# A change to a kernel

A Trainium2 kernel in raw Bass. Each change is traced through the code before it is run; then its result is given, and at the end why.

## The inputs

From the reference program:

~~~python
kernel_name = 'mk_flamingo_gated_d1_seqx_r8_5054a7'
~~~

The reference program's inputs, by name, type and shape:

~~~text
x: float32 [8, 128, 512]
ctx_4096: float32 [8, 128, 512]
mask_BxSxS2_bk0: bool [8, 128, 128]
g_xattn: float32 [1]
g_ffn: float32 [1]
L0_xattn_position_bias: float32 [32, 128, 128]
L0_xattn_ln_weight: float32 [512]
L0_xattn_w_q: float32 [4096, 512]
L0_xattn_w_k: float32 [4096, 512]
L0_xattn_w_v: float32 [4096, 512]
L0_xattn_w_out: float32 [512, 4096]
L0_ffn_router_w: float32 [512, 16]
L0_ffn_router_b: float32 [16]
L0_ffn_router_bias: float32 [16]
L0_ffn_ew1: float32 [16, 512, 128]
L0_ffn_eb1: float32 [16, 128]
L0_ffn_ew2: float32 [16, 512, 128]
L0_ffn_eb2: float32 [16, 128]
L0_ffn_ew3: float32 [16, 128, 512]
L0_ffn_eb3: float32 [16, 512]
L0_ffn_sw1: float32 [512, 256]
L0_ffn_sb1: float32 [256]
L0_ffn_sw2: float32 [512, 256]
L0_ffn_sb2: float32 [256]
L0_ffn_sw3: float32 [256, 512]
L0_ffn_sb3: float32 [512]
~~~

## The kernel

This version passes the check below. Parts that the changes do not touch are left out, as marked.

~~~python
from contextlib import ExitStack
import concourse.bass as bass
from concourse import mybir
F32 = mybir.dt.float32
F32R = mybir.dt.float32r
I32 = mybir.dt.int32
U8 = mybir.dt.uint8
ALU = mybir.AluOpType
ACT = mybir.ActivationFunctionType
AX = mybir.AxisListType
P = 128
B = 8
D = 512
C = D // P
T = B * P
H = 32
G = 4
NG = H // G
HALF = T // 2
BH = B // 2
E = 16
EG = 4
EM = E // EG
SH = 2
TOP = 2
NB = (TOP * T + E * (P - 1)) // P
NS = NB + 1
assert NS == H
POOL_ADDS = 7
GP = 32
W12 = 2 * C * P
EPS = 1e-5
BIG = 1e30
def need(eng, sem, count):
    if not isinstance(count, int) or count > 0:
        eng.wait_ge(sem, count)
def build(nc, x, ctxT, mask, gains, pbias, lnw, wqk, wv, wo, sw12, sw3, ew12, eb12, ew3, rw, rb, b3, out):
    with ExitStack() as stack:
        base = (nc.sbuf_base + 63) // 64 * 64
        top = [0]
        def place(name, shape, dtype, at=None):
            size = 1
            for n in shape[1:]:
                size *= n
            size = (size * (1 if dtype == U8 else 4) + 31) // 32 * 32
            if at is None:
                at, top[0] = top[0], top[0] + size
            return nc.alloc_sbuf_tensor_at(name, shape, dtype, offset=base + at)
        def room(size):
            at, top[0] = top[0], top[0] + size
            return at
        at_ctx_hi, at_ctx_lo = room(C * T * 4), room(C * T * 4)
        ctx_hi = place("ctx_hi", [P, C, T], F32R, at_ctx_hi)
        ctx_lo = place("ctx_lo", [P, C, T], F32R, at_ctx_lo)
        ctx_raw = place("ctx_raw", [P, C, T], F32, at_ctx_lo)
        at_wqk = room(4 * W12 * 4)
        wqk_hi = place("wqk_hi", [P, 2, 2, C, P], F32R, at_wqk)
        wqk_lo = place("wqk_lo", [P, 2, 2, C, P], F32R, at_wqk + 2 * W12 * 4)
        wqk_raw = place("wqk_raw", [P, 2, 2, C, P], F32, at_wqk + 2 * W12 * 4)
        at_wv = room(2 * C * D * 4)
        wv_hi = place("wv_hi", [P, C, D], F32R, at_wv)
        wv_lo = place("wv_lo", [P, C, D], F32R, at_wv + C * D * 4)
        wv_raw = place("wv_raw", [P, C, D], F32, at_wv + C * D * 4)
        at_xT = room(2 * C * T * 4)
        xT_hi = place("xT_hi", [P, C, T], F32R, at_xT)
        xT_lo = place("xT_lo", [P, C, T], F32R, at_xT + C * T * 4)
        acc = place("acc", [P, B, D], F32)
        at_wo = room(2 * G * D * 4)
        wo_hi = place("wo_hi", [P, G, D], F32R, at_wo)
        wo_lo = place("wo_lo", [P, G, D], F32R, at_wo + G * D * 4)
        wo_raw = place("wo_raw", [P, G, D], F32, at_wo + G * D * 4)
        at_v = room(B * G * P * 4)
        v_s = place("v_s", [P, B, G * P], F32, at_v)
        at_attn = room(2 * G * T * 4)
        attn_hi = place("attn_hi", [P, G, T], F32R, at_attn)
        attn_lo = place("attn_lo", [P, G, T], F32R, at_attn + G * T * 4)
        at_qk = room(2 * T * 4)
        qT = place("qT", [P, T], F32, at_qk)
        kT = place("kT", [P, T], F32, at_qk + T * 4)
        at_s = room(T * 4)
# ... lines 81 to 105 left out
        before = place("before", [P, P], F32)
# ... lines 107 to 140 left out
        def two(name, cols):
            at, cursor[0] = cursor[0], cursor[0] + 2 * cols * 4
            return [place(f"{name}{n}", [P, cols], F32, at + n * cols * 4) for n in range(2)]
# ... lines 144 to 148 left out
        assert cursor[0] <= at_attn + (2 * SH + 2) * T * 4
        y_pick = place("y_pick", [P, TOP, B, D], F32, at_ctx_hi)
        cursor = [at_wo]
        def small(name, shape, dtype=F32):
            size = 4
            for n in shape[1:]:
                size *= n
            at, cursor[0] = cursor[0], cursor[0] + (size + 31) // 32 * 32
            return place(name, shape, dtype, at)
# ... lines 158 to 173 left out
        gate_raw = small("gate_raw", [P, TOP, B])
        gate_f = small("gate_f", [P, TOP, B])
        block_no_i = small("block_no_i", [1, NS], I32)
        block_no = small("block_no", [1, NS])
# ... lines 178 to 185 left out
        def bank(name):
            return stack.enter_context(nc.psum_tensor(name, [P, D], F32))
# ... lines 188 to 193 left out
        ps_x = ps_turn + ps_score + ps_attn + ps_turn
        ps_x2 = ps_turn * (B // 2)
        ps_h1 = [ps_job[0], ps_attn[0]]
        ps_h2 = [ps_job[1], ps_attn[1]]
        x_slots = nc.dram_tensor("x_slots", (NS * P, D), F32, kind="Internal").ap()
        y_slots = nc.dram_tensor("y_slots", (NS * P, D), F32, kind="Internal").ap()
        x_slot_blocks = x_slots.rearrange("(b p) d -> b p d", p=P)
        y_slot_blocks = y_slots.rearrange("(b p) d -> b p d", p=P)
        def sem(name):
            return stack.enter_context(nc.semaphore(name))
# ... lines 204 to 245 left out
        xbT_psum, xbT_sbuf, hb_psum, hb_biased, silu_b_done, hb_gated, hbT_psum, hbT_sbuf, yb_psum, yb_sbuf = map(
            sem, ("xbT_psum", "xbT_sbuf", "hb_psum", "hb_biased", "silu_b_done", "hb_gated", "hbT_psum",
                  "hbT_sbuf", "yb_psum", "yb_sbuf"))
        gate_raw_ready, stores_known, gate_ready, y_scaled, first_added = map(
            sem, ("gate_raw_ready", "stores_known", "gate_ready", "y_scaled", "first_added"))
        b3_hi_done, b3_split, gates_hi_done = map(sem, ("b3_hi_done", "b3_split", "gates_hi_done"))
        final_ready, stored = sem("final_ready"), sem("stored")
        dve_chain = sem("dve_chain")
        block = stack.enter_context(nc.Block())
        def pair_loop(eng, step):
            step(0, 0, -1)
            step(1, 1, 0)
            step(2, 0, 0)
            with eng.Fori(1, NB // 2 - 2) as pair:
                step(2 * pair + 1, 1, pair)
                step(2 * pair + 2, 0, pair)
            for b in range(NB - 4, NB):
                step(b, b % 2, (b - 1) // 2)
        @block.sync
        def _(sp):
# ... lines 266 to 268 left out
            for t in range(B):
                sp.dma_start(acc[:, t], x[t]).then_inc(x_in[t], 16)
            sp.dma_start(wqk_raw[:, 0], wqk[0]).then_inc(wqk_in[0], 16)
            def load_step(g, j, first):
# ... lines 273 to 306 left out
            def load_x(b, k):
                sp.dma_start(xb[k][:], x_slot_blocks[b]).then_inc(xb_in[k], 16)
            def owner_of(b):
                return sp.value_load(owner[0:1, bass.ds(b, 1)], min_val=0, max_val=E - 1)
            def load_bias(e, k):
                sp.dma_start(bias_b[k][:], eb12[e].partition_broadcast(P)).then_inc(bias_b_in[k], 16)
            def store_y(b, k):
                sp.wait_ge(yb_sbuf, b + 1)
                sp.dma_start(y_slot_blocks[b], y_out[k][:]).then_inc(y_stored[k], 16)
            def block_step(b, k, pair):
                static = isinstance(b, int)
                if not (static and b + 1 >= NB):
                    e = owner_of(b + 1)
                    need(sp, hb_biased, b)
                    load_bias(e, 1 - k)
                if not (static and b + 4 >= NB):
                    sp.wait_ge(xbT_psum, b + 3)
                    load_x(b + 4, k)
                if not (static and b == 0):
                    store_y(b - 1, 1 - k)
            sp.wait_ge(h_psum, 4 * SH)
            def load_w3(n):
                some = slice(n * E // 4, (n + 1) * E // 4)
                sp.dma_start(w3_s[:, some], ew3[some].rearrange("e p d -> p e d")).then_inc(ew3_in, 16)
# ... lines 331 to 345 left out
            for t in range(B):
                sp.wait_ge(final_ready, t + 1)
                sp.dma_start(out[t], y_pick[:, 1, t]).then_inc(stored, 16)
            sp.wait_ge(stored, 16 * B)
        @block.gpsimd
        def _(pool):
# ... lines 352 to 363 left out
            def to_minus_half(dst, src, count):
                pool.wait_ge(var_ready, count)
                nc.gpsimd.tensor_tensor(dst, src, minus_half[:, 0:src.shape[1]], ALU.pow).then_inc(rstd_ready, 1)
            to_minus_half(rstd[:], rstd[:], 1)
            to_minus_half(rms[:], rms[:], 2)
            def bias_step(g, j, first):
                i = G * g + j
                if first and j == 0:
                    pool.wait_ge(mask_done, 1)
                pool.wait_ge(pos_in[j % 2], 16 * (2 * g + j // 2 + 1))
                need(pool, score_biased, 2 * i)
                nc.gpsimd.tensor_tensor(score_bias[:], mask_bias[:],
                                        pos_bias[:, j % 2].unsqueeze(1).broadcast_to([P, B, P]),
                                        ALU.add).then_inc(bias_ready, 1)
# ... lines 378 to 380 left out
                for j in range(G):
                    bias_step(g, j, False)
            for t in range(B):
                to_minus_half(rstd[:, t:t + 1], rstd[:, t:t + 1], 3 + t)
                pool.wait_ge(rstd_ready, 3 + t)
                nc.gpsimd.tensor_tensor(shift[:, t:t + 1], neg_mean[:, t:t + 1], rstd[:, t:t + 1],
                                        ALU.mult).then_inc(shift_ready, 1)
            pool.wait_ge(o_psum, B * NG)
            nc.gpsimd.iota(rank_i[:], pattern=[[0, B], [-1, E]], base=E, channel_multiplier=0).then_inc(rank_done, 1)
            nc.gpsimd.iota(block_no_i[:], pattern=[[1, NS]], base=0, channel_multiplier=0).then_inc(rank_done, 1)
            nc.gpsimd.memset(gates[:, 0:1, :], 1.0).then_inc(rank_done, 1)
            nc.gpsimd.memset(gates3[:], 0.0).then_inc(rank_done, 1)
            nc.gpsimd.iota(round_up_i[:], pattern=[[-1, 2]], base=1, channel_multiplier=0).then_inc(rank_done, 1)
            for n in range(2):
                nc.gpsimd.memset(scan[n][:, 0:E // 2], 0.0).then_inc(rank_done, 1)
            nc.gpsimd.memset(cum[:, 0, :], 0.0).then_inc(rank_done, 1)
            for padded in (masks_before, sums[0], sums[1]):
                nc.gpsimd.memset(padded[:, 0:B], 0.0).then_inc(rank_done, 1)
            pool.wait_ge(xn_ready, 2 * B)
            pool.wait_ge(cleared, 2 * 16 * NS)
            for n in range(TOP):
                pool.wait_ge(slots_ready, n + 1)
                for t in range(B):
                    nc.gpsimd.indirect_dma_start(
                        out=x_slots, out_offset=bass.IndirectOffsetOnAxis(ap=slot_i[n][:, t:t + 1], axis=0),
                        in_=x2n[:, t], in_offset=None, bounds_check=NB * P - 1, oob_is_err=False).then_inc(scattered, 16)
            pool.wait_ge(shared_added, B)
            pool.wait_ge(gate_raw_ready, 1)
            pool.wait_ge(stores_known, 1)
            stores = [pool.value_load(stores_i[0:1, k:k + 1], min_val=P, max_val=16 * NB) for k in range(2)]
            for k in range(2):
                pool.wait_ge(y_stored[k], stores[k])
            nc.gpsimd.tensor_tensor(gate_f[:].rearrange("p n t -> p (n t)"), gate_raw[:].rearrange("p n t -> p (n t)"),
                                    gain[:, 1:2].broadcast_to([P, TOP * B]), ALU.mult).then_inc(gate_ready, 1)
            def pick_up(t):
                for n in range(TOP):
                    nc.gpsimd.indirect_dma_start(
                        out=y_pick[:, n, t], out_offset=None, in_=y_slots,
                        in_offset=bass.IndirectOffsetOnAxis(ap=slot_i[n][:, t:t + 1], axis=0),
                        bounds_check=NB * P - 1, oob_is_err=False).then_inc(y_pick_in[t], 16)
            def add_first(t):
                pool.wait_ge(y_pick_in[t], 16 * TOP)
                nc.gpsimd.tensor_tensor(y_pick[:, 0, t], y_pick[:, 0, t], gate_f[:, 0, t:t + 1].broadcast_to([P, D]),
                                        ALU.mult).then_inc(y_scaled, 1)
                pool.wait_ge(y_scaled, t + 1)
                nc.gpsimd.tensor_tensor(acc[:, t], acc[:, t], y_pick[:, 0, t], ALU.add).then_inc(first_added, 1)
            pool.wait_ge(gate_ready, 1)
            for t in range(B):
                pick_up(t)
                if t >= 2:
                    add_first(t - 2)
            add_first(POOL_ADDS - 1)
        @block.tensor
        def _(pe):
            def three(psum, pairs, closed=True):
                n = len(pairs)
                for k, (l_hi, l_lo, r_hi, r_lo) in enumerate(pairs):
                    nc.tensor.matmul(psum, l_lo, r_hi, start=(k == 0), stop=False)
                    nc.tensor.matmul(psum, l_hi, r_lo, start=False, stop=False)
                    last = nc.tensor.matmul(psum, l_hi, r_hi, start=False, stop=(closed and k == n - 1))
                return last
            def cols(t, w=P):
                return slice(t * w, (t + 1) * w)
            def turn_tokens(src, t, psum):
                for c in range(C):
                    last = nc.tensor.transpose(psum[t][:, cols(c)], src[:, t, cols(c)], ident[:])
                last.then_inc(xT_psum, 1)
            def project_qk(g, j, which, half):
                hi, lo = (xT_hi, xT_lo) if which == 0 else (ctx_hi, ctx_lo)
                tok = cols(half, HALF)
                three(ps_job[half][:], [(wqk_hi[:, j % 2, which, c], wqk_lo[:, j % 2, which, c],
                                         hi[:, c, tok], lo[:, c, tok]) for c in range(C)]).then_inc(qk_psum, 1)
            def project_v(t):
                three(ps_job[t % 2][:], [(ctx_hi[:, c, cols(t)], ctx_lo[:, c, cols(t)], wv_hi[:, c], wv_lo[:, c])
                                         for c in range(C)]).then_inc(v_psum, 1)
            def project_out(t):
                three(ps_job[t % 2][:], [(attn_hi[:, s, cols(t)], attn_lo[:, s, cols(t)], wo_hi[:, s], wo_lo[:, s])
                                         for s in range(G)]).then_inc(o_psum, 1)
            def score(i):
                need(pe, qk_sbuf, 4 * i + 4)
                for half in range(2):
                    need(pe, score_biased, 2 * i - 1 + half)
                    for b in range(BH):
                        tok = cols(BH * half + b)
                        last = nc.tensor.matmul(ps_score[half][:, cols(b)], qT[:, tok], kT[:, tok], start=True, stop=True)
                    last.then_inc(score_psum, 1)
            def turn_probs(i):
                for half in range(2):
                    pe.wait_ge(probs_ready, 2 * i + 1 + half)
                    need(pe, pT_sbuf, 2 * i - 1 + half)
                    for b in range(BH):
                        last = nc.tensor.transpose(ps_turn[half][:, cols(b)], probs[:, half, b], ident[:])
                    last.then_inc(pT_psum, 1)
            def attend(i, slot):
                for half in range(2):
                    pe.wait_ge(pT_sbuf, 2 * i + 1 + half)
                    need(pe, attn_split, 2 * i - 1 + half)
                    for b in range(BH):
                        last = nc.tensor.matmul(ps_attn[half][:, cols(b)], v_s[:, BH * half + b, cols(slot)],
                                                pT[:, half, cols(b)], start=True, stop=True)
                    last.then_inc(attn_psum, 1)
            def head_step(g, j, first):
                i = G * g + j
# ... lines 484 to 486 left out
                if j == 1 and not first:
                    pe.wait_ge(wo_split, g)
                    pe.wait_ge(attn_split, 2 * G * g)
                    for t in range(B):
                        if t < 2:
                            pe.wait_ge(v_sbuf, B * g + B - 1 + t)
                        else:
                            pe.wait_ge(o_added, B * (g - 1) + t - 1)
                        project_out(t)
                pe.wait_ge(wqk_split, i + 1)
                for half in range(2):
                    if j == 1 and not first:
                        pe.wait_ge(o_added, B * (g - 1) + B - 1 + half)
                    elif first and j == 0:
                        pe.wait_ge(v_sbuf, 3 + half)
                    else:
                        pe.wait_ge(qk_sbuf, 4 * (i - 1) + 3 + half)
                    project_qk(g, j, 1, half)
# ... lines 505 to 523 left out
                if j == 0 and not first:
                    pe.wait_ge(wv_split, C + g)
                    for t in range(B):
                        if t < 2:
                            pe.wait_ge(qk_sbuf, 4 * i + 3 + t)
                        else:
                            pe.wait_ge(v_sbuf, B * g + t - 1)
                        project_v(t)
            def turn_when_free(t):
                pe.wait_ge(xn_ready, t + 1)
                if t < 6:
                    pe.wait_ge(v_sbuf, ps_first_v.index(ps_x[t]) + 1)
                else:
                    pe.wait_ge(xT_split, t - 5)
                turn_tokens(xn, t, ps_x)
# ... lines 539 to 556 left out
            def out_part(t, heads):
                for s in heads:
                    psum = ps_out[t % 4][:]
                    nc.tensor.matmul(psum, attn_lo[:, s, cols(t)], wo_hi[:, s], start=(s == 0), stop=False)
                    nc.tensor.matmul(psum, attn_hi[:, s, cols(t)], wo_lo[:, s], start=False, stop=False)
                    last = nc.tensor.matmul(psum, attn_hi[:, s, cols(t)], wo_hi[:, s], start=False, stop=(s == G - 1))
                if s == G - 1:
                    last.then_inc(o_psum, 1)
            def out_ahead(t):
                if t < 2:
                    pe.wait_ge(qk_sbuf, 4 * (H - 1) + 3 + t)
                else:
                    pe.wait_ge(score_biased, 2 * (H - 1) + t - 1)
                out_part(t, range(G - 1))
            def turn_x2(t):
                pe.wait_ge(xn_ready, B + t + 1)
                if t < 2:
                    pe.wait_ge(pT_sbuf, 2 * H)
                else:
                    pe.wait_ge(xT_split, B + t - 1)
                turn_tokens(x2n, t, ps_x2)
            score(H - 1)
            pe.wait_ge(wo_split, NG)
            pe.wait_ge(attn_split, 2 * (H - 1))
            out_ahead(0)
            out_ahead(1)
            turn_probs(H - 1)
            out_ahead(2)
            attend(H - 1, G - 1)
            out_ahead(3)
            for t in range(4):
                pe.wait_ge(attn_split, 2 * H)
                out_part(t, [G - 1])
            for t in range(4, B):
                pe.wait_ge(o_added, B * (NG - 1) + t - 3)
                out_part(t, range(G))
                if t == 4:
                    turn_x2(0)
                turn_x2(t - 3)
            def shared_h(n, which, half, chunks=range(C)):
                tok = cols(half, HALF)
                psum = (ps_h1, ps_h2)[which][half]
                if n:
                    pe.wait_ge((silu_done, h_gated)[which], half + 1)
                for c in chunks:
                    w_hi, w_lo = w12_hi[n][:, which, c], w12_lo[n][:, which, c]
                    nc.tensor.matmul(psum[:], w_lo, xT_hi[:, c, tok], start=(c == 0), stop=False)
                    nc.tensor.matmul(psum[:], w_hi, xT_lo[:, c, tok], start=False, stop=False)
                    last = nc.tensor.matmul(psum[:], w_hi, xT_hi[:, c, tok], start=False, stop=(c == C - 1))
                if C - 1 in chunks:
                    last.then_inc(h_psum, 1)
            pe.wait_ge(w12_split, 1)
            pe.wait_ge(xT_split, B + 4)
            pe.wait_ge(o_added, B * (NG - 1) + 6)
            shared_h(0, 0, 0)
            turn_x2(5)
            shared_h(0, 1, 0)
            turn_x2(6)
            pe.wait_ge(rw_split, 1)
            pe.wait_ge(o_added, B * NG)
            for half in range(2):
                pe.wait_ge(xT_split, B + BH * (half + 1))
                tok = cols(half, HALF)
                three(ps_score[half][0:E, :], [(rw_hi[:, c], rw_lo[:, c], xT_hi[:, c, tok], xT_lo[:, c, tok])
                                               for c in range(C)]).then_inc(logitsT_psum, 1)
                if half == 0:
                    turn_x2(7)
            def turn_logits(half):
                pe.wait_ge(logits_copied, half + 1)
                for t in range(BH * half, BH * (half + 1)):
                    last = nc.tensor.transpose(ps_turn[0][:, cols(t, E)], logitsT[:, cols(t)], ident[0:E, 0:E])
                last.then_inc(logits_psum, 1)
            turn_logits(0)
            shared_h(0, 0, 1, range(0, 1))
            turn_logits(1)
            shared_h(0, 0, 1, range(1, C))
            shared_h(0, 1, 1)
            pe.wait_ge(w12_split, 2)
            shared_h(1, 0, 0)
            shared_h(1, 1, 0)
            shared_h(1, 0, 1)
            shared_h(1, 1, 1)
            pe.wait_ge(const_done, 4)
            pe.wait_ge(counts_ready, 1)
            masks = rt[10]
            nc.tensor.matmul(ps_score[1][:, 0:B * E], before[:], masks[:].rearrange("p t e -> p (t e)"),
                             start=True, stop=False)
            nc.tensor.matmul(ps_score[1][:, 0:B * E], ones[:], cum[:, 0:B].rearrange("p t e -> p (t e)"),
                             start=False, stop=True)
            nc.tensor.matmul(ps_score[1][:, B * E:(B + 1) * E], ones[:], cum[:, B],
                             start=True, stop=True).then_inc(rank_psum, 1)
            pe.wait_ge(gates_done, 3)
            pe.wait_ge(logits_read, 1)
            for half in range(2):
                for b in range(BH):
                    last = nc.tensor.transpose((ps_score, ps_turn)[half][0][0:3 * GP, cols(b)],
                                               gates3[:, BH * half + b].rearrange("p n e -> p (n e)"), ident[:])
                last.then_inc(gT_psum, 1)
            for n in range(SH):
                pe.wait_ge(w3_split, n + 1)
            for t in range(B):
                if t % 4 == 0:
                    pe.wait_ge(h_split, 2 * (SH - 1) + t // 4 + 1)
                if t < 2:
                    pe.wait_ge((silu_done, h_gated)[t], 2 * SH - 1)
                else:
                    pe.wait_ge(shared_added, t - 1)
                three(ps_job[t % 2][:], [(hT_hi[n][:, cols(t)], hT_lo[n][:, cols(t)], w3_hi[n][:], w3_lo[n][:])
                                         for n in range(SH)], closed=False)
                if t == 0:
                    pe.wait_ge(gT_sbuf, 2)
                    pe.wait_ge(b3_split, 2)
                nc.tensor.matmul(ps_job[t % 2][:], gT[:, cols(t)], b3_s[:], start=False, stop=True)\
                  .then_inc(shared_psum, 1)
            def turn_x(b, k, loads):
                pe.wait_ge(xb_in[k], 16 * loads)
                need(pe, xbT_sbuf, b - 1)
                for c in range(C):
                    last = nc.tensor.transpose(ps_turn[k][:, cols(c)], xb[k][:, cols(c)], ident[:])
                last.then_inc(xbT_psum, 1)
            def turn_h(b, k):
                pe.wait_ge(hb_gated, b + 1)
                need(pe, hbT_sbuf, b - 1)
                nc.tensor.transpose(ps_score[k][:, 0:P], h_gate_b[k][:], ident[:]).then_inc(hbT_psum, 1)
            def owner_of(b):
                return pe.value_load(owner[0:1, bass.ds(b, 1)], min_val=0, max_val=E - 1)
            def block_y(b, k, e):
                pe.wait_ge(hbT_sbuf, b + 1)
                need(pe, yb_sbuf, b - 1)
                nc.tensor.matmul(ps_job[k][:], hT_b[k][:], w3_s[:, e], start=True, stop=True).then_inc(yb_psum, 1)
            def block_step(b, k, pair):
# ... lines 688 to 697 left out
                last.then_inc(hb_psum, 1)
                e_before = owner_of(b - 1) if not static and k == 1 else held[0]
                held[0] = e
                if not (static and b + 2 >= NB):
# ... lines 702 to 716 left out
        def _(act):
# ... lines 718 to 720 left out
            def copy(dst, src):
                return nc.scalar.activation(dst, src, ACT.Copy)
            def tokens_hi(t, n, psum):
                act.wait_ge(xT_psum, n + 1)
                copy(xT_hi[:, :, t * P:(t + 1) * P],
                     psum[t][:].rearrange("p (c k) -> p c k", c=C)).then_inc(xT_hi_done, 1)
            def exps(i, half):
                act.wait_ge(max_done, 2 * i + 1 + half)
                for b in range(BH):
                    last = nc.scalar.activation(probs[:, half, b], probs[:, half, b], ACT.Exp,
                                                bias=neg_max[:, half, b:b + 1],
                                                accum_out=row_sum[:, half, b:b + 1])
                last.then_inc(exp_done, 1)
            def take_qk(i, n, dst, half):
                act.wait_ge(qk_psum, 4 * i + n + 1)
                copy(dst[:, half * HALF:(half + 1) * HALF], ps_job[half][:]).then_inc(qk_sbuf, 1)
            def take_v(g, t):
                act.wait_ge(v_psum, B * g + t + 1)
                copy(v_s[:, t], ps_job[t % 2][:]).then_inc(v_sbuf, 1)
            def take_pT(i):
                for half in range(2):
                    act.wait_ge(pT_psum, 2 * i + 1 + half)
                    copy(pT[:, half], ps_turn[half][:]).then_inc(pT_sbuf, 1)
            def take_attn_hi(i, slot):
                for half in range(2):
                    act.wait_ge(attn_psum, 2 * i + 1 + half)
                    copy(attn_hi[:, slot, half * HALF:(half + 1) * HALF], ps_attn[half][:]).then_inc(attn_hi_done, 1)
            def scaled(dst, src, scale, shift):
                return nc.scalar.activation(dst, src, ACT.Identity, bias=shift, scale=scale)
# ... lines 750 to 755 left out
            def take_first_v(t):
                act.wait_ge(v_psum, t + 1)
                copy(v_s[:, t], ps_first_v[t][:]).then_inc(v_sbuf, 1)
            for t in range(B):
                scaled(xn[:, t], acc[:, t], rms_scale[:, t:t + 1], rms_shift[:, t:t + 1]).then_inc(x_normed, 1)
                if t >= 1:
                    take_first_v(t - 1)
            take_first_v(B - 1)
            def head_step(g, j, first):
# ... lines 765 to 769 left out
                if before:
                    exps(i - 1, 1)
                else:
                    for t in range(3):
                        tokens_hi(t, t, ps_x)
# ... lines 775 to 787 left out
            for j in range(G):
                head_step(0, j, True)
                for t in (2 * j, 2 * j + 1):
                    scaled(acc[:, t], acc[:, t], rstd[:, t:t + 1], shift[:, t:t + 1]).then_inc(ln_ready, 1)
            with act.Fori(1, NG) as g:
                for j in range(G):
# ... lines 794 to 798 left out
            def split_w12(n):
                act.wait_ge(w12_in[n], 16)
                copy(w12_hi[n][:].rearrange("p w c k -> p (w c k)"), w12_raw[n][:, 0:W12]).then_inc(w12_hi_done, 1)
            def split_w3(n):
                act.wait_ge(w3_in[n], 16)
                copy(w3_hi[n][:], w3_raw[n][:]).then_inc(w3_hi_done, 1)
            def normalise_x2(t):
                act.wait_ge(shift_ready, t + 1)
                scaled(x2n[:, t], acc[:, t], rstd[:, t:t + 1], shift[:, t:t + 1]).then_inc(xn_ready, 1)
            for t in range(B):
                normalise_x2(t)
                if t >= 1:
                    tokens_hi(t - 1, B + t - 1, ps_x2)
                if t in (1, 3):
                    split_w12(t // 2)
                if t in (4, 5):
                    split_w3(t - 4)
            tokens_hi(B - 1, 2 * B - 1, ps_x2)
            for half in range(2):
                act.wait_ge(logitsT_psum, half + 1)
# ... lines 819 to 831 left out
            def take_xbT(b, k):
                act.wait_ge(xbT_psum, b + 1)
                copy(xbT[k][:], ps_turn[k][:]).then_inc(xbT_sbuf, 1)
            def take_y(b, k, stores):
                act.wait_ge(yb_psum, b + 1)
                need(act, y_stored[k], 16 * stores)
                copy(y_out[k][:], ps_job[k][:]).then_inc(yb_sbuf, 1)
            def block_step(b, k, pair):
                static = isinstance(b, int)
                act.wait_ge(hb_biased, b + 1)
                nc.scalar.activation(silu_b[k][:], h_b[k][:, 0:P], ACT.Silu).then_inc(silu_b_done, 1)
                if not (static and b + 2 >= NB):
                    take_xbT(b + 2, k)
                if not (static and b == 0):
                    take_y(b - 1, 1 - k, pair)
# ... lines 847 to 851 left out
        def _(dve):
            V = nc.vector
            links = [0]
            def chain(ins):
                links[0] += 1
                ins.then_inc(dve_chain, 1)
                dve.wait_ge(dve_chain, links[0])
            def split(hi, lo, raw, in_sem, in_count, hi_sem, done_sem, count):
                dve.wait_ge(in_sem, in_count)
                V.tensor_copy(hi, raw).then_inc(hi_sem, 1)
                dve.wait_ge(hi_sem, count)
                V.tensor_tensor(lo, raw, hi, ALU.subtract).then_inc(done_sem, 1)
            def tokens_lo(t, n, psum):
                dve.wait_ge(xT_hi_done, n + 1)
                tok = slice(t * P, (t + 1) * P)
                V.tensor_tensor(xT_lo[:, :, tok], psum[t][:].rearrange("p (c k) -> p c k", c=C),
                                xT_hi[:, :, tok], ALU.subtract).then_inc(xT_split, 1)
# ... lines 869 to 875 left out
            for t in range(B):
                dve.wait_ge(x_in[t], 16)
                last = V.bn_stats(stats[:, t], acc[:, t])
            chain(last)
            for t in range(B):
# ... lines 881 to 884 left out
            V.scalar_tensor_tensor(out=shift[:], in0=mean_var[:, :, 0], scalar=-1.0, in1=rstd[:],
                                   op0=ALU.mult, op1=ALU.mult)
            chain(V.tensor_tensor(rms[:], mean_var[:, :, 1], rstd[:], ALU.mult))
            chain(V.tensor_tensor(rms[:], rms[:], rstd[:], ALU.mult))
            V.tensor_scalar(rms[:], rms[:], EPS, None, ALU.add).then_inc(var_ready, 1)
            dve.wait_ge(rstd_ready, 2)
            V.tensor_tensor(rms_shift[:], shift[:], rms[:], ALU.mult)
            V.tensor_tensor(rms_scale[:], rstd[:], rms[:], ALU.mult).then_inc(rms_ready, 1)
            split(wqk_hi[:, 0], wqk_lo[:, 0], wqk_raw[:, 0], wqk_in[0], 16, wqk_hi_done, wqk_split, 1)
            dve.wait_ge(lnw_in, 16)
            for t in range(B):
                dve.wait_ge(x_normed, t + 1)
                V.tensor_tensor(xn[:, t], xn[:, t], lnw_s[:], ALU.mult).then_inc(xn_ready, 1)
            dve.wait_ge(mask_in, 16)
            V.tensor_scalar(mask_bias[:], mask_u8[:], -1.0, BIG, ALU.add, ALU.mult).then_inc(mask_done, 1)
            dve.wait_ge(mask_done, 1)
            chain(V.tensor_reduce(any_mask[:], mask_bias[:], AX.X, ALU.max))
            chain(V.tensor_scalar(any_mask[:], any_mask[:], -1.0, None, ALU.is_ge))
            for t in range(B):
                tokens_lo(t, t, ps_x)
            dve.wait_ge(rw_in, 16)
            chain(V.tensor_copy(rw_hi[:], rw_raw[:]))
            V.tensor_tensor(rw_lo[:], rw_raw[:], rw_hi[:], ALU.subtract).then_inc(rw_split, 1)
            def bias_and_max(i):
                dve.wait_ge(bias_ready, i + 1)
                for half in range(2):
                    dve.wait_ge(score_psum, 2 * i + 1 + half)
                    V.tensor_tensor(probs[:, half], ps_score[half][:].rearrange("p (b k) -> p b k", b=BH),
                                    score_bias[:, BH * half:BH * (half + 1)], ALU.add).then_inc(score_biased, 1)
                for half in range(2):
                    dve.wait_ge(score_biased, 2 * i + 1 + half)
                    V.tensor_reduce(neg_max[:, half], probs[:, half], AX.X, ALU.max, negate=True).then_inc(max_done, 1)
            def normalise(i, count):
                for half in range(2):
                    dve.wait_ge(exp_done, 2 * i + 1 + half)
                    V.reciprocal(row_inv[:, half], row_sum[:, half]).then_inc(count, 1)
                    dve.wait_ge(count, 4 * i + 2 * half + 1)
                    V.tensor_tensor(row_scale[:, half], row_inv[:, half], any_mask[:, BH * half:BH * (half + 1)],
                                    ALU.mult).then_inc(count, 1)
                    dve.wait_ge(count, 4 * i + 2 * half + 2)
                    V.tensor_tensor(probs[:, half], probs[:, half],
                                    row_scale[:, half].unsqueeze(2).broadcast_to([P, BH, P]),
                                    ALU.mult).then_inc(probs_ready, 1)
            def take_attn_lo(i, slot):
                for half in range(2):
                    dve.wait_ge(attn_hi_done, 2 * i + 1 + half)
                    tok = slice(half * HALF, (half + 1) * HALF)
                    V.tensor_tensor(attn_lo[:, slot, tok], ps_attn[half][:], attn_hi[:, slot, tok],
                                    ALU.subtract).then_inc(attn_split, 1)
            def add_out(g, t):
                dve.wait_ge(o_psum, B * g + t + 1)
                return V.tensor_tensor(acc[:, t], ps_job[t % 2][:], acc[:, t], ALU.add)
            def head_step(g, j, first):
                i = G * g + j
                before = not (first and j == 0)
                if before:
                    bias_and_max(i - 1)
                if j == 0 and not first:
                    split(wv_hi[:], wv_lo[:], wv_raw[:], wv_in, 16 * g, wv_hi_done, wv_split, C + g)
                if j == 1 and not first:
                    for t in range(B):
                        add_out(g - 1, t).then_inc(o_added, 1)
                n = (j + 1) % 2
                if before:
                    normalise(i - 1, row_scaled)
                split(wqk_hi[:, n], wqk_lo[:, n], wqk_raw[:, n], wqk_in[n], 16 * (2 * g + (j + 1) // 2 + 1),
                      wqk_hi_done, wqk_split, i + 2)
                if j == 3:
                    split(wo_hi[:], wo_lo[:], wo_raw[:], wo_in, 16 * (g + 1), wo_hi_done, wo_split, g + 1)
                if before:
                    take_attn_lo(i - 1, (j - 1) % G)
            for j in range(G):
                head_step(0, j, True)
            dve.wait_ge(ln_ready, B)
            with dve.Fori(1, NG) as g:
                for j in range(G):
                    head_step(g, j, False)
            def add_residual(t):
                V.scalar_tensor_tensor(out=acc[:, t], in0=acc[:, t], scalar=gain[:, 0:1], in1=x_res[:, t],
                                       op0=ALU.mult, op1=ALU.add).then_inc(residual_added, 1)
            bias_and_max(H - 1)
            dve.wait_ge(gain_done, 1)
            dve.wait_ge(x_res_in, 16)
            dve.wait_ge(o_added, B * (NG - 1))
            for t in range(2):
                add_residual(t)
            normalise(H - 1, row_scaled)
            for t in range(2, B):
                add_residual(t)
            take_attn_lo(H - 1, G - 1)
            def w12_lo_part(buf, count):
                dve.wait_ge(w12_hi_done, count)
                V.tensor_tensor(w12_lo[buf][:].rearrange("p w c k -> p (w c k)"), w12_raw[buf][:, 0:W12],
                                w12_hi[buf][:].rearrange("p w c k -> p (w c k)"), ALU.subtract).then_inc(w12_split, 1)
            def w3_lo_part(buf, count):
                dve.wait_ge(w3_hi_done, count)
                V.tensor_tensor(w3_lo[buf][:], w3_raw[buf][:], w3_hi[buf][:], ALU.subtract).then_inc(w3_split, 1)
            for t in range(B):
                dve.wait_ge(o_psum, B * (NG - 1) + t + 1)
                dve.wait_ge(residual_added, t + 1)
                V.scalar_tensor_tensor(out=acc[:, t], in0=ps_out[t % 4][:], scalar=gain[:, 0:1], in1=acc[:, t],
                                       op0=ALU.mult, op1=ALU.add).then_inc(o_added, 1)
                dve.wait_ge(o_added, B * (NG - 1) + t + 1)
                chain(V.bn_stats(stats[:, t], acc[:, t]))
                chain(V.bn_aggr(mean_var[:, t], stats[:, t]))
                V.tensor_scalar(neg_mean[:, t:t + 1], mean_var[:, t, 0:1], -1.0, None, ALU.mult)
                V.tensor_scalar(rstd[:, t:t + 1], mean_var[:, t, 1:2], EPS, None, ALU.add).then_inc(var_ready, 1)
                if t >= 3:
                    tokens_lo(t - 3, B + t - 3, ps_x2)
                if t in (3, 5):
                    w12_lo_part(t // 4, t // 4 + 1)
            for t in range(B - 3, B):
                tokens_lo(t, B + t, ps_x2)
            for n in range(SH):
                w3_lo_part(n, n + 1)
            def gate_h(n, half):
                dve.wait_ge(h_psum, 4 * n + 2 * half + 2)
                need(dve, h_split, 2 * (n - 1) + half + 1 if n else 0)
                dve.wait_ge(silu_done, 2 * n + half + 1)
                V.scalar_tensor_tensor(out=hT[:, half], in0=ps_h2[half][:], scalar=w12_raw[n][:, W12 + 1:W12 + 2],
                                       in1=silu[:, half], op0=ALU.add, op1=ALU.mult).then_inc(h_gated, 1)
            def h_lo(n, half):
                dve.wait_ge(h_hi_done, 2 * n + half + 1)
                tok = slice(half * HALF, (half + 1) * HALF)
                V.tensor_tensor(hT_lo[n][:, tok], hT[:, half], hT_hi[n][:, tok], ALU.subtract).then_inc(h_split, 1)
            def along(a, n):
                return a.unsqueeze(2).broadcast_to([P, B, n])
            def pick_first(src, rank, tiles, ones, n):
                chain(V.tensor_reduce(ones[0][:], src[:], AX.X, ALU.max))
                chain(V.tensor_tensor(tiles[0][:], src[:], along(ones[0][:], n), ALU.is_equal))
                chain(V.tensor_tensor(tiles[1][:], tiles[0][:], rank, ALU.mult))
                chain(V.tensor_reduce(ones[1][:], tiles[1][:], AX.X, ALU.max))
                chain(V.tensor_tensor(tiles[2][:], tiles[1][:], along(ones[1][:], n), ALU.is_equal))
                return tiles[2]
            def pick_two(src, less, rank, tiles, ones, n):
                one = pick_first(src, rank, tiles[0:3], ones[0:2], n)
                chain(V.scalar_tensor_tensor(out=less[:], in0=one[:], scalar=-BIG, in1=src[:],
                                             op0=ALU.mult, op1=ALU.add))
                two = pick_first(less, rank, tiles[3:6], ones[2:4], n)
                return one, two
            dve.wait_ge(b3_in, 16)
            V.tensor_copy(b3_s[:], b3_raw[:]).then_inc(b3_hi_done, 1)
            dve.wait_ge(b3_hi_done, 1)
            V.tensor_tensor(b3_s[2 * GP:], b3_raw[2 * GP:], b3_s[2 * GP:], ALU.subtract).then_inc(b3_split, 2)
            logits, shifted = rt[0], rt[1]
            dve.wait_ge(logits_psum, 2)
            dve.wait_ge(rb_in, 16)
            V.tensor_tensor(logits[:], ps_turn[0][:, 0:B * E].rearrange("p (t e) -> p t e", t=B),
                            rb_s[:, 0].unsqueeze(1).broadcast_to([P, B, E]), ALU.add).then_inc(logits_read, 1)
            dve.wait_ge(logits_read, 1)
            chain(V.tensor_reduce(r1[0][:], logits[:], AX.X, ALU.max))
            V.tensor_tensor(shifted[:], logits[:], along(r1[0][:], E), ALU.subtract).then_inc(router_in, 1)
            dve.wait_ge(rank_done, 11)
            rank = rt[2]
            V.tensor_copy(block_no[:], block_no_i[:])
            V.tensor_copy(round_up[:], round_up_i[:])
            chain(V.tensor_copy(rank[:], rank_i[:]))
            dve.wait_ge(router_exp, 1)
            chain(V.tensor_reduce(r1[1][:], shifted[:], AX.X, ALU.add))
            chain(V.reciprocal(r1[2][:], r1[1][:]))
            chain(V.tensor_tensor(shifted[:], shifted[:], along(r1[2][:], E), ALU.mult))
            scores = rt[0]
            chain(V.tensor_tensor(scores[:], shifted[:], rb_s[:, 1].unsqueeze(1).broadcast_to([P, B, E]), ALU.add))
            gate_h(0, 0)
            chain(V.tensor_reduce(rg[0][:], scores[:].rearrange("p t (g m) -> p t g m", g=EG), AX.X, ALU.max))
            one, two = pick_two(rg[0], rg[1], rank[:, :, 0:EG], rg[2:8], r1[3:7], EG)
            gate_h(0, 1)
            chain(V.tensor_tensor(rg[8][:], one[:], two[:], ALU.add))
            chain(V.tensor_scalar(rg[9][:], rg[8][:], -1.0, BIG, ALU.add, ALU.mult))
            kept = rt[1]
            chain(V.tensor_tensor(kept[:].rearrange("p t (g m) -> p (t g) m", g=EG),
# ... lines 1056 to 1064 left out
            V.tensor_tensor(cum[:, 1:], sums[1][:, B:], sums[1][:, B - 4:2 * B - 4], ALU.add).then_inc(counts_ready, 1)
            chain(V.tensor_tensor(gates[:, 1:1 + E, :].rearrange("p e t -> p t e"), masks[:], scores[:], ALU.mult))
            V.tensor_copy(gates_hi[:], gates[:]).then_inc(gates_hi_done, 1)
            dve.wait_ge(gates_hi_done, 1)
# ... lines 1069 to 1080 left out
            src, dst = scan
            for d in (1, 2, 4, 8):
                chain(V.tensor_tensor(dst[:, E // 2:], src[:, E // 2:], src[:, E // 2 - d:E // 2 + E - d], ALU.add))
                src, dst = dst, src
            end = src[:, E // 2:]
            chain(V.tensor_tensor(first_slot[:], end, nblocks[:], ALU.subtract))
            slots = rt[2]
            chain(V.scalar_tensor_tensor(
                out=slots[:], in0=first_slot[:].unsqueeze(1).broadcast_to([P, B, E]), scalar=float(P),
                in1=ps_score[1][:, 0:B * E].rearrange("p (t e) -> p t e", t=B), op0=ALU.mult, op1=ALU.add))
            for n in range(TOP):
                chain(V.tensor_tensor(rt[9][:], picked[n][:], slots[:], ALU.mult))
                chain(V.tensor_reduce(slot_f[n][:], rt[9][:], AX.X, ALU.add))
                V.tensor_copy(slot_i[n][:], slot_f[n][:]).then_inc(slots_ready, 1)
            gate_h(1, 0)
            h_lo(1, 0)
            chain(V.tensor_tensor(ended[:], block_no[:].unsqueeze(2).broadcast_to([1, NS, E]),
                                  end[0:1].unsqueeze(1).broadcast_to([1, NS, E]), ALU.is_ge))
            chain(V.tensor_reduce(owner_f[:], ended[:], AX.X, ALU.add))
            V.tensor_scalar(owner[:], owner_f[:], float(E - 1), None, ALU.min).then_inc(owner_ready, 1)
            gate_h(1, 1)
            h_lo(1, 1)
            chain(V.tensor_tensor(stores_i[:], round_up[:], end[0:1, E - 1:E].broadcast_to([1, 2]), ALU.add))
            chain(V.tensor_scalar(stores_i[:], stores_i[:], 1, None, ALU.arith_shift_right))
            V.tensor_scalar(stores_i[:], stores_i[:], 4, None, ALU.logical_shift_left).then_inc(stores_known, 1)
            for n in range(TOP):
                chain(V.tensor_tensor(rt[9][:], picked[n][:], scores[:], ALU.mult))
                last = V.tensor_reduce(gate_raw[:, n], rt[9][:], AX.X, ALU.add)
                if n == 0:
                    chain(last)
            last.then_inc(gate_raw_ready, 1)
            for t in range(B):
                dve.wait_ge(shared_psum, t + 1)
                V.scalar_tensor_tensor(out=acc[:, t], in0=ps_job[t % 2][:], scalar=gain[:, 1:2], in1=acc[:, t],
                                       op0=ALU.mult, op1=ALU.add).then_inc(shared_added, 1)
            def take_hT(b, k):
                dve.wait_ge(hbT_psum, b + 1)
                V.tensor_copy(hT_b[k][:], ps_score[k][:, 0:P]).then_inc(hbT_sbuf, 1)
            def block_step(b, k, pair):
                if not (isinstance(b, int) and b == 0):
                    take_hT(b - 1, 1 - k)
                dve.wait_ge(hb_psum, b + 1)
                dve.wait_ge(bias_b_in[k], 16 * (pair + 2 - k))
                V.tensor_tensor(h_b[k][:], ps_attn[k][:, 0:2 * P], bias_b[k][:], ALU.add).then_inc(hb_biased, 1)
                dve.wait_ge(silu_b_done, b + 1)
                V.tensor_tensor(h_gate_b[k][:], silu_b[k][:], h_b[k][:, P:2 * P], ALU.mult).then_inc(hb_gated, 1)
            pair_loop(dve, block_step)
            take_hT(NB - 1, 0)
            dve.wait_ge(gate_ready, 1)
            for t in range(B):
                dve.wait_ge(y_pick_in[t], 16 * TOP)
                if t < POOL_ADDS:
                    dve.wait_ge(first_added, t + 1)
                else:
                    chain(V.scalar_tensor_tensor(out=acc[:, t], in0=y_pick[:, 0, t], scalar=gate_f[:, 0, t:t + 1],
                                                 in1=acc[:, t], op0=ALU.mult, op1=ALU.add))
                V.scalar_tensor_tensor(out=y_pick[:, 1, t], in0=y_pick[:, 1, t], scalar=gate_f[:, 1, t:t + 1],
                                       in1=acc[:, t], op0=ALU.mult, op1=ALU.add).then_inc(final_ready, 1)
def kernel(x, ctx_4096, mask_BxSxS2_bk0, g_xattn, g_ffn, L0_xattn_position_bias, L0_xattn_ln_weight,
           L0_xattn_w_q, L0_xattn_w_k, L0_xattn_w_v, L0_xattn_w_out, L0_ffn_router_w, L0_ffn_router_b,
           L0_ffn_router_bias, L0_ffn_ew1, L0_ffn_eb1, L0_ffn_ew2, L0_ffn_eb2, L0_ffn_ew3, L0_ffn_eb3,
           L0_ffn_sw1, L0_ffn_sb1, L0_ffn_sw2, L0_ffn_sb2, L0_ffn_sw3, L0_ffn_sb3):
    import numpy as np
    import concourse.bacc as bacc
    from concourse.bass_utils import run_bass_kernel_spmd as run
    def chunks(wT, width):
        return wT.reshape(C, P, -1, width).transpose(2, 1, 0, 3)
    wq = chunks(np.asarray(L0_xattn_w_q).T, P)
    wk = chunks(np.asarray(L0_xattn_w_k).T, P)
    wqk = np.stack([wq, wk], axis=2)
    wqk = np.concatenate([wqk, wqk[:1]])
    wv = chunks(np.asarray(L0_xattn_w_v).T, G * P)
    wo = np.asarray(L0_xattn_w_out).T.reshape(NG, G, P, D).transpose(0, 2, 1, 3)
    sw12 = np.concatenate([chunks(np.asarray(L0_ffn_sw1), P).reshape(SH, P, C * P),
                           chunks(np.asarray(L0_ffn_sw2), P).reshape(SH, P, C * P),
                           np.asarray(L0_ffn_sb1).reshape(SH, P, 1), np.asarray(L0_ffn_sb2).reshape(SH, P, 1)], axis=2)
    ew12 = np.concatenate([np.asarray(L0_ffn_ew1).reshape(E, C, P, P), np.asarray(L0_ffn_ew2).reshape(E, C, P, P)],
                          axis=3).transpose(0, 2, 1, 3)
    b3 = np.concatenate([np.asarray(L0_ffn_sb3)[None], np.asarray(L0_ffn_eb3)])
    b3_three = np.zeros((3, GP, D), b3.dtype)
    b3_three[:, :E + 1] = b3
    arrays = {
        "x": np.asarray(x),
        "ctxT": np.asarray(ctx_4096).reshape(T, C, P).transpose(2, 1, 0),
        "mask": np.asarray(mask_BxSxS2_bk0),
        "gains": np.concatenate([np.asarray(g_xattn), np.asarray(g_ffn)]),
        "pbias": np.asarray(L0_xattn_position_bias),
        "lnw": np.asarray(L0_xattn_ln_weight),
        "wqk": wqk,
        "wv": wv,
        "wo": wo,
        "sw12": sw12,
        "sw3": np.asarray(L0_ffn_sw3).reshape(SH, P, D),
        "ew12": ew12,
        "eb12": np.concatenate([np.asarray(L0_ffn_eb1), np.asarray(L0_ffn_eb2)], axis=1),
        "ew3": np.asarray(L0_ffn_ew3),
        "rw": np.asarray(L0_ffn_router_w).reshape(C, P, E).transpose(1, 0, 2),
        "rb": np.stack([np.asarray(L0_ffn_router_b), np.asarray(L0_ffn_router_bias)]),
        "b3": b3_three.reshape(3 * GP, D),
    }
    nc = bacc.Bacc("TRN2", target_bir_lowering=False, num_devices=1)
    args = []
    for name in arrays:
        a = arrays[name] = np.ascontiguousarray(arrays[name])
        args.append(nc.dram_tensor(f"{name}_dram", a.shape, mybir.dt.from_np(a.dtype), kind="ExternalInput").ap())
    out = nc.dram_tensor("out_dram", (B, P, D), F32, kind="ExternalOutput").ap()
    build(nc, *args, out)
    result = run(nc, [{f"{name}_dram": a for name, a in arrays.items()}], core_ids=[0])
    return result.results[0]["out_dram"]
~~~

## The check

Each version is built for the chip and then run in the instruction-level simulator with its race detector on. The run must end, and the outputs must be finite and agree with the reference within bounds. A version can fail by a data race, a semaphore race, a deadlock, NaN or inf, wrong values, a read of memory that it has not written, or a refusal by the build. The simulator fills memory that was never written with NaN and refuses most reads of bytes that still belong to an earlier tile. The race detector takes semaphore waits and drains, with what follows from them, as order. Queue order serves between TensorE's matmuls and transposes, except in the row-tile case below; on another engine it does not order a compute instruction's write after an earlier compute instruction's read, whatever the distance. It also counts as data races, when nothing orders them, two engines on one PSUM bank and 32-partition quadrant, reads included; two matmuls from different row tiles of one tiling mode into one bank and quadrant; and two Pool instructions in which different Q7 cores both read or both write the same 16 partitions, the cores being counted from each operand's start partition. A wait on an engine's compute instruction covers its earlier compute instructions. Most reads of SBUF or PSUM bytes last written under another tensor's name are refused, padding included.

## Change 1, to the kernel above

~~~diff
--- before.py
+++ after.py
@@ -26,7 +26,6 @@
 NB = (TOP * T + E * (P - 1)) // P
 NS = NB + 1
 assert NS == H
-POOL_ADDS = 7
 GP = 32
 W12 = 2 * C * P
 EPS = 1e-5
@@ -429,7 +428,8 @@
                 pick_up(t)
                 if t >= 2:
                     add_first(t - 2)
-            add_first(POOL_ADDS - 1)
+            for t in range(B - 2, B):
+                add_first(t)
         @block.tensor
         def _(pe):
             def three(psum, pairs, closed=True):
@@ -610,8 +610,9 @@
             pe.wait_ge(o_added, B * (NG - 1) + 6)
             shared_h(0, 0, 0)
             turn_x2(5)
+            turn_x2(6)
             shared_h(0, 1, 0)
-            turn_x2(6)
+            turn_x2(7)
             pe.wait_ge(rw_split, 1)
             pe.wait_ge(o_added, B * NG)
             for half in range(2):
@@ -619,8 +620,6 @@
                 tok = cols(half, HALF)
                 three(ps_score[half][0:E, :], [(rw_hi[:, c], rw_lo[:, c], xT_hi[:, c, tok], xT_lo[:, c, tok])
                                                for c in range(C)]).then_inc(logitsT_psum, 1)
-                if half == 0:
-                    turn_x2(7)
             def turn_logits(half):
                 pe.wait_ge(logits_copied, half + 1)
                 for t in range(BH * half, BH * (half + 1)):
@@ -989,12 +988,13 @@
                 chain(V.bn_aggr(mean_var[:, t], stats[:, t]))
                 V.tensor_scalar(neg_mean[:, t:t + 1], mean_var[:, t, 0:1], -1.0, None, ALU.mult)
                 V.tensor_scalar(rstd[:, t:t + 1], mean_var[:, t, 1:2], EPS, None, ALU.add).then_inc(var_ready, 1)
-                if t >= 3:
-                    tokens_lo(t - 3, B + t - 3, ps_x2)
-                if t in (3, 5):
-                    w12_lo_part(t // 4, t // 4 + 1)
+                if t == 3:
+                    w12_lo_part(0, 1)
+                for n in {3: [0], 4: [1], 5: [2, 3], 7: [4]}.get(t, []):
+                    tokens_lo(n, B + n, ps_x2)
             for t in range(B - 3, B):
                 tokens_lo(t, B + t, ps_x2)
+            w12_lo_part(1, 2)
             for n in range(SH):
                 w3_lo_part(n, n + 1)
             def gate_h(n, half):
@@ -1129,11 +1129,7 @@
             dve.wait_ge(gate_ready, 1)
             for t in range(B):
                 dve.wait_ge(y_pick_in[t], 16 * TOP)
-                if t < POOL_ADDS:
-                    dve.wait_ge(first_added, t + 1)
-                else:
-                    chain(V.scalar_tensor_tensor(out=acc[:, t], in0=y_pick[:, 0, t], scalar=gate_f[:, 0, t:t + 1],
-                                                 in1=acc[:, t], op0=ALU.mult, op1=ALU.add))
+                dve.wait_ge(first_added, t + 1)
                 V.scalar_tensor_tensor(out=y_pick[:, 1, t], in0=y_pick[:, 1, t], scalar=gate_f[:, 1, t:t + 1],
                                        in1=acc[:, t], op0=ALU.mult, op1=ALU.add).then_inc(final_ready, 1)
 def kernel(x, ctx_4096, mask_BxSxS2_bk0, g_xattn, g_ffn, L0_xattn_position_bias, L0_xattn_ln_weight,
~~~

### Trace

1. Hunks in order.
 - `POOL_ADDS` is removed.
 - Pool's tail becomes `add_first(6)` and `add_first(7)`. It touches acc, y_pick, `y_scaled` and `first_added`.
 - On PE, `turn_x2(6)` moves before `shared_h(0, 1, 0)`, and `turn_x2(7)` comes after it, ahead of the router matmuls. These touch the ps_turn banks, `xT_psum`, `xT_split`.
 - On DVE, `w12_lo_part(0, 1)` at t = 3 now precedes `tokens_lo(0)`. The tokens run 0 at t=3, 1 at t=4, 2 and 3 at t=5, none at t=6, 4 at t=7, then 5, 6, 7. `w12_lo_part(1, 2)` follows them.
 - On DVE's final loop, every t waits `first_added`, and one chained add is removed.

2. Names and indices. Printed uses of `POOL_ADDS` were the Pool tail and the DVE branch, both replaced. The Pool loop runs `add_first(t - 2)` for t = 2..7, giving 0..5; `range(B - 2, B)` adds 6 and 7. So `first_added` reaches 8, and DVE's last wait is for 8. The dictionary gives tokens 0, 1, 2, 3, 4 and the following loop gives 5, 6, 7: eight, each once, in order. `xT_split` therefore still ends at 16 with each value meaning the same token.

3. Pool's eighth add. Could Pool touch acc[:, 7] while DVE does? Pool waits `shared_added` 8 before the gathers, which covers DVE's last earlier write of acc[:, 7]. DVE next reads it after `first_added` 8. y_pick[:, 0, 7] is written by a gather counted in `y_pick_in[7]`, and Pool waits 32 on it. The scale increments `y_scaled` to 8 and Pool waits for 8 before the add, which the Trainium skill's GPSIMD page asks for only when another core wrote the bytes; here the wait is present in any case. Both operands are in SBUF and start at partition 0. gate_f is Pool's own output, awaited through `gate_ready` 1. DVE reads y_pick[:, 1, 7] after `y_pick_in[7]`; Pool touches only plane 0. The removed chain was the last user of `links`, so no later count shifts.

4. First DVE trip changed, t = 3. Could `w12_lo_part(0, 1)` before `tokens_lo(0)` close a cycle? It waits `w12_hi_done` 1, from ACT's `split_w12(0)` at ACT t = 1, after normalise_x2(1) and `tokens_hi(0, 8)`. The latter needs `xT_psum` 9, from PE `turn_x2(0)` after out_part(4). out_part(4) waits `o_added` 56 + 1, DVE t = 0. `turn_x2(0)` needs `xn_ready` 9 and `pT_sbuf` 64, neither of which needs DVE's token 0. The chain ends without DVE t = 3's tail. The `w12_in` load is a DMA whose issue lines are left out. For reuse of memory by w12_lo[0], the wait on ACT's split covers its earlier tokens_hi(0), so nothing that the old order gave is lost.

5. DVE t = 4, token 1: `xT_hi_done` 10 comes from ACT t = 2, which needs `turn_x2(1)` on PE in the t = 4 trip and normalise_x2(2), from DVE t = 2. It closes.

6. DVE t = 5, the earliest-moved token. Token 2 needs `turn_x2(2)` on PE t = 5, after `xT_split` 9 (token 0, done). Token 3 needs `turn_x2(3)`, on PE t = 6 after out_part(6). Does that path need DVE t = 6? out_part(6) waits `o_added` 56 + 3, DVE t = 2. `turn_x2(3)` waits `xn_ready` 12 (DVE t = 3's statistics, through Pool and ACT) and `xT_split` 10 (token 1, DVE t = 4). ACT's tokens_hi(3, 11) follows normalise_x2(4), which needs `shift_ready` 5, hence `var_ready` 7 from DVE t = 4. It also follows `split_w12(1)`, a DMA wait. Nothing points at DVE t = 6, so no cycle.

7. DVE t = 6 needs out_part(6), issued before `turn_x2(3)`. DVE t = 7 needs out_part(7): PE first passes turn_x2(3), already satisfied, and `o_added` 60, DVE t = 3. Token 4 then needs `turn_x2(4)`: `xn_ready` 13 and `xT_split` 11 (token 2). ACT's tokens_hi(4) follows split_w3(0) and normalise_x2(5); the latter's `var_ready` is raised in DVE t = 5 ahead of the tokens. It closes as far as printed: the SP lines that issue the sw3 load are left out, so whether that load waits on `w12_split` 2 cannot be read.

8. PE after the loop. It waits `xT_split` 12 (tokens 0..3) and `o_added` 62, DVE t = 5. `turn_x2(5)` waits 12. `turn_x2(6)` waits 13, token 4, done at DVE t = 7, which asks only for out_part(7) and turn_x2(4), both earlier on PE. `turn_x2(7)` waits 14, token 5, whose transpose precedes. `xn_ready` 16 depends on DVE t = 7's add and its statistics, not on PE's later router matmuls. No cycle.

9. PSUM banks. ps_x2 alternates ps_turn[0] and ps_turn[1]. `turn_x2(6)` overwrites token 4's bank; `xT_split` 13 comes after tokens_lo(4), which itself waited tokens_hi(4), so both readers are finished. `turn_x2(7)` against token 5 closes in the same way at 14. Could `turn_logits(0)` write ps_turn[0] while token 6 is read? It follows the router's half 1, whose wait is `xT_split` 16, covering tokens 6 and 7. The moved transposes touch ps_turn, while shared_h(0, ., 0) uses ps_job, so accumulation groups there are in other banks.

10. Router reads. Half 0 waits 12 and reads xT columns 0..511, tokens 0..3. Half 1 waits 16. ACT takes tokens_hi(7) before its wait on `logitsT_psum`, and PE issues turn_x2(7) before either half, so ACT is not held back. `shared_h(0, 0, 0)` reads the same first four tokens after 12 and w12_lo[0] after `w12_split` 1.

11. Late `w12_lo_part(1, 2)`. PE's wait for `w12_split` 2 stands before shared_h(1, 0, 0), after all of turn_x2 and turn_logits(1). DVE reaches the subtraction after tokens 5..7, needing only turn_x2(7). PE does not hold that behind `w12_split` 2. turn_logits needs ACT's copies, not DVE; DVE meets `logits_psum` after the subtraction, so neither waits in a ring. w12_raw[1] survives at least in its bias column, which gate_h(1, .) reads later. gate_h(0, 0) comes after the subtraction on DVE, and shared_h(1, 0, 0) waits ACT's silu of n = 0, an order unchanged.

12. Weighing. No fault was met. The riskiest new access is tokens_lo(3) at DVE t = 5, which asks for a transpose one PE trip ahead; it is closed by `pe.wait_ge(o_added, B * (NG - 1) + t - 3)`, asking at t = 6 only for DVE t = 2. Pool's new acc write is closed by `dve.wait_ge(first_added, t + 1)`. The remaining doubt is the omitted SP issue of the sw12 and sw3 loads. The forecast is a pass.

Verdict before the run: it passes the check (chance of passing: 89 in 100).

### Result

The version passed the check.

## Why change 1 passed

A near version deadlocked:

~~~text
DeadlockException: Deadlock detected!
simulate(): machine quiescent with 7 timeline(s) still parked — deadlock:
  The program has branches, so an instruction said to be still to come may never run.
  Core 0: PL is stuck at I-875 (TensorTensor, kernel.py:426): y_scaled (Sem228) is 7 and must be >= 8. Everything found on this core that adds to it has run; PL I-873 (TensorTensor, kernel.py:423) is the last in program order.
  Core 0: SP is stuck at I-600 (DMACopy, kernel.py:348): final_ready (Sem233) is 6 and must be >= 7. DVE I-4454 (TensorScalarPtr, kernel.py:1137) would add 1, but DVE is stuck at it; 1 more instruction would add to it.
[cut]
~~~

From that version to this one:

~~~diff
--- before.py
+++ after.py
@@ -27,5 +27,4 @@
 NS = NB + 1
 assert NS == H
-POOL_ADDS = 8
 GP = 32
 W12 = 2 * C * P
@@ -430,5 +429,6 @@
                 if t >= 2:
                     add_first(t - 2)
-            add_first(POOL_ADDS - 1)
+            for t in range(B - 2, B):
+                add_first(t)
         @block.tensor
         def _(pe):
@@ -1130,9 +1130,5 @@
             for t in range(B):
                 dve.wait_ge(y_pick_in[t], 16 * TOP)
-                if t < POOL_ADDS:
-                    dve.wait_ge(first_added, t + 1)
-                else:
-                    chain(V.scalar_tensor_tensor(out=acc[:, t], in0=y_pick[:, 0, t], scalar=gate_f[:, 0, t:t + 1],
-                                                 in1=acc[:, t], op0=ALU.mult, op1=ALU.add))
+                dve.wait_ge(first_added, t + 1)
                 V.scalar_tensor_tensor(out=y_pick[:, 1, t], in0=y_pick[:, 1, t], scalar=gate_f[:, 1, t:t + 1],
                                        in1=acc[:, t], op0=ALU.mult, op1=ALU.add).then_inc(final_ready, 1)
~~~

The break was closest at Pool's tail. In `add_first(t)` each multiply adds 1 to `y_scaled`, and Pool then waits for `t + 1`, so every t from 0 up must run once. Inside the loop, `add_first(t - 2)` under `t >= 2` covers 0 to 5. The lines `for t in range(B - 2, B):` and `add_first(t)` supply 6 and 7, so `y_scaled` and `first_added` both reach 8.

The near version had `POOL_ADDS = 8` and the single tail call `add_first(POOL_ADDS - 1)`, that is `add_first(7)`, with 6 skipped. Its multiply was the seventh, so "y_scaled (Sem228) is 7 and must be >= 8", and everything that adds to it had run. Pool stopped before the accumulating add, leaving `first_added` at 6. DVE needs 7 for t = 6, so `final_ready` stayed at 6 and SP waited for 7, as the message shows.

The first kernel used the same tail safely: `POOL_ADDS` was 7, so the tail call was `add_first(6)`, and DVE did the add for t = 7. The deciding rule is the code's own count, confirmed by the message: where each increment adds 1, a wait for n needs n increments.

On a chip. No chip run of this version is shown, and a pass in the simulator leaves that open.

The trace in hindsight. Step 2 decided it: indices 0..5, then 6 and 7, so `first_added` reaches 8; step 3 carries `y_scaled` to 8. Step 3 has one false clause, "Pool touches only plane 0": `pick_up` issues gathers into `y_pick[:, n, t]` for n = 0 and 1. Only Pool's compute stays in plane 0, and the wait on `y_pick_in[7]` for 32 covers both gathers.

The recounted token waits in steps 4 to 10 hold. Step 11's copies for `turn_logits` and the silu increments rest on left-out lines, as does the load issue in steps 4, 7 and 12. The pass settles in the simulator the doubt over the sw12 and sw3 loads.

To carry over. When a loop bound or constant moves work to another engine, list every index the pipelined loop and its tail call cover, and compare the total increments with each `t + 1` wait.
